# A change to a kernel

A Trainium2 kernel in raw Bass for eight cores. Each change is traced through the code before it is run; then its result is given, and at the end why.

## The inputs

From the reference program:

~~~python
kernel_name = 'mk_conv_preact_d2_conv_nchw256_r2_b7f186'
~~~

The reference program's inputs, by name, type and shape, before any split over the cores:

~~~text
x: float32 [16, 128, 56, 56]
L0_conv_ke_w: float32 [128, 16, 3, 3]
L0_conv_ke_g: float32 [128]
L0_conv_ke_b: float32 [128]
L0_conv_em1_w: float32 [64, 128, 1, 1]
L0_conv_em1_g: float32 [64]
L0_conv_em1_b: float32 [64]
L0_conv_em2_w: float32 [144, 32, 1, 1]
L0_conv_em2_bias: float32 [144]
L0_conv_gn_g: float32 [144]
L0_conv_gn_b: float32 [144]
L0_conv_c1_w: float32 [128, 64, 1, 1]
L0_conv_c1_g: float32 [128]
L0_conv_c1_b: float32 [128]
L0_conv_bn_g: float32 [128]
L0_conv_bn_b: float32 [128]
L0_conv_se1_w: float32 [64, 128, 1, 1]
L0_conv_se1_bias: float32 [64]
L0_conv_se_g: float32 [64]
L0_conv_se_b: float32 [64]
L0_conv_se2_w: float32 [256, 64, 1, 1]
L0_conv_se2_bias: float32 [256]
L1_conv_offset_w: float32 [18, 128, 3, 3]
L1_conv_offset_b: float32 [18]
L1_conv_deform_w: float32 [128, 128, 3, 3]
L1_conv_gn_gamma: float32 [128]
L1_conv_gn_beta: float32 [128]
~~~

## The kernel

This version passes the check below. Parts that the changes do not touch are left out, as marked.

~~~python
from contextlib import ExitStack
from itertools import groupby
import numpy as np
import concourse.bass as bass
from concourse import mybir
from concourse.alu_op_type import AluOpType as ALU
ACT = mybir.ActivationFunctionType
F32 = mybir.dt.float32
F32R = mybir.dt.float32r
BF16 = mybir.dt.bfloat16
I32 = mybir.dt.int32
C = 128
CORES = 8
IMAGES = 2
HW = 56
PIX = HW * HW
PADW = HW + 2
TAPS = 9
ROWS = 8
CHUNKS = HW // ROWS
CPX = ROWS * HW
EPS = 1e-5
BN_SCALE = float(np.float32(1.0) / np.sqrt(np.float32(1.0 + EPS)))
HID = 64
SP = 8
# ... lines 26 to 29 left out
TILES = (HW - WIN) // TSTEP + 1
EDGE = WIN - REACH - 1
SRC = WIN * WIN
START = [0] + [EDGE + TSTEP * i for i in range(TILES - 2)] + [HW - EDGE]
SIZE = [EDGE] + [TSTEP] * (TILES - 2) + [EDGE]
ORDER = list(range(TILES - 2)) + [TILES - 1, TILES - 2]
AXES = 2
OFFCH = AXES * TAPS
REP = 32
CROWS = 5
OFFK = 3 * REP + CROWS
OFF_ROUNDS = ((0, 1, 2, 3), (4, 5, 6))
QUARTER = 32
QUARTERS = C // QUARTER
COLS = 3
STAGED = COLS * QUARTER
# ... lines 46 to 49 left out
SLOW_SRC = SLOW_ROWS * HW
# ... lines 51 to 82 left out
        rows = range(START[ORDER[s]], START[ORDER[s]] + SIZE[ORDER[s]])
# ... lines 84 to 107 left out
def hats_at(g, t):
# ... lines 109 to 111 left out
    first = [q] if q % (TILES * TAPS) == 0 else []
    return first + ([q + 1] if (q + 1) % (TILES * TAPS) else [])
# ... lines 114 to 124 stand in the diff
    out = []
    if c < CHUNKS:
        out += [("ke", n, c, row) for row in range(COLS)] + [("k", n, c), ("c1", n, c), ("v", n, c)]
# ... lines 128 to 136 left out
def work_order():
    ke = lambda n, c: [("ke", n, c, row) for row in range(COLS)] + [("k", n, c)]
    c1 = lambda n, c: [("c1", n, c), ("v", n, c)]
    em1 = lambda n, c: [("em1", n, c), ("h", n, c)]
    em2 = lambda n, c: [("em2", n, c), ("w_stats", n, c)]
    tap = lambda n, c, *ps: [("tap", n, c, p) for p in ps]
    out = [("x_stats", 0), ("x_mean", 0), ("x_scale", 0), ("x_norm", 0), ("x_stats", 1), ("x_mean", 1), ("x_scale", 1),
           ("keep_clock", 10)]
    for c in range(CHUNKS + 2):
        turn = part_b_pieces(0, c)
        if c == 0:
            turn += [*em1(0, 0), ("keep_clock", 8)]
        elif c == 1:
# ... lines 150 to 158 stand in the diff
        rest += ke(1, s)[:1] if conv else []
        rest += [("w_stats", 1, s - 3)] if s >= 3 else []
        rest += ke(1, s)[1:2] if conv else []
# ... lines 162 to 169 left out
    for u in range(CHUNKS * TAPS):
# ... lines 171 to 174 left out
        while rest and spent * (CHUNKS - 1) * TAPS <= u * total:
            spent += cost.get(rest[0][0], 0)
# ... lines 177 to 187 stand in the diff
        early += [("y_relu", 1, c - 1)] if c else []
    steps = len(OFF_ROUNDS) * TAPS
    for u in range(steps):
# ... lines 191 to 200 stand in the diff
    def at(s, t, *stages):
        beside.setdefault((s, t), []).extend(stages)
    for i in range(len(OFF_ROUNDS)):
# ... lines 204 to 244 left out
ORDER_OF_WORK = work_order()
ORDER_PLACE = {stage: i for i, stage in enumerate(ORDER_OF_WORK)}
SMALLS = ("x_mean", "w_mean", "rows", "hidden", "logits", "x1_mean", "d_mean", "far")
SMALL = {stage: i for i, stage in enumerate(stage for stage in ORDER_OF_WORK if stage[0] in SMALLS)}
ROOTS = ("x_scale", "w_scale", "x1_scale", "d_scale")
ROOT = {stage: i for i, stage in enumerate(stage for stage in ORDER_OF_WORK if stage[0] in ROOTS)}
def bank_uses():
    places, latest, taken, held = {}, {}, {}, set()
    beside_deform = [0]
    def take(use, *banks):
        before = []
        for b in banks:
            if latest.get(b) is not None and latest[b] not in before:
                before.append(latest[b])
            latest[b] = use
            taken[b] = len(places)
        places[use] = banks, before
# ... lines 262 to 264 left out
    def ring(use):
# ... lines 266 to 268 left out
        take(use, b)
        return b
# ... lines 271 to 277 stand in the diff
            take(("c1", *at), 2 if at[0] == 0 else 4)
        elif stage == "em1":
# ... lines 280 to 308 left out
BANKS = bank_uses()
class Steps:
    def __init__(self, sem, per):
        self.sem, self.per = sem, per
    def value(self, image, k):
        return image * self.per + k
def build(nc, dram):
    x_d, out_d = dram["x"], dram["out"]
    ctx = ExitStack()
    with ctx:
        def sb(name, shape, dt=F32, scope=ctx):
            return scope.enter_context(nc.sbuf_tensor(name, shape, dt))
        def sem(name, per=0):
            s = ctx.enter_context(nc.semaphore(name))
            return Steps(s, per)
        ident = sb("ident", [C, C])
        pair_avg = sb("pair_avg", [C, C])
        gsel = sb("gsel_sb", [C, C])
        ones = sb("ones_sb", [C, C])
# ... lines 328 to 334 left out
        inv_hi = sb("inv_hi", [C, TAPS, C], F32R)
        inv_lo = sb("inv_lo", [C, TAPS, C], F32R)
# ... lines 337 to 341 left out
        gn3 = sb("gn3", [C, 3, TAPS])
# ... lines 343 to 350 left out
        y_im = sb("y_im", [C, PIX])
# ... lines 352 to 357 left out
        st = sb("st", [C, CHUNKS, 6])
# ... lines 359 to 370 left out
        gw = sb("gw", [C, 3, TAPS])
        sums = sb("sums", [C, 2, IMAGES, CHUNKS])
        gap = sb("gap", [C, 4])
        att = sb("att", [C, 8])
# ... lines 375 to 385 left out
        S = sb("S", [C, s_edge + s_mid])
# ... lines 387 to 390 left out
        x_of = x_0, x_1
        xp_of = xp_0, xp
        vp_of = vp_0, vp
        h_of = h_0, h_im
        k_of = d_im, k_im
        y_of = xp_0[:].rearrange("p h w -> p (h w)")[:, 0:PIX], y_im
# ... lines 397 to 402 left out
        parts_of = (parts_view(d_im[:, 0:3 * CPX]), parts_view(y_im[:, PIX // 2:PIX // 2 + 3 * CPX]))
        rests_of = tuple(ap.rearrange("p (r q) -> p r q", r=rounds)
# ... lines 405 to 411 stand in the diff
        slow_g = S[0:SLOW_SRC, 0:SLOW_CHUNKS * C].rearrange("p (u c) -> p u c", c=C)
        slow_S = gT[0:SLOW_SRC].rearrange("p j c -> p (j c)")[:, 0:2 * CPX].rearrange("p (a q) -> p a q", a=2)
        pair = [ctx.enter_context(nc.psum_tensor(f"pair{i}", [C, 2, 512], F32)) for i in range(4)]
        bank = [pair[i // 2][:, i % 2, :] for i in range(8)]
        small = bank[7]
# ... lines 417 to 419 left out
        x_in = [[sem(f"x_in_{n}_{i}") for i in range(2)] for n in range(IMAGES)]
        coords_in = sem("coords_in")
        out_stored = sem("out_stored")
        pool_set = sem("pool_set")
        vecs_set = sem("vecs_set")
# ... lines 425 to 434 stand in the diff
        x_moments_ready = sem("x_moments_ready")
        x1_moments_ready = sem("x1_moments_ready")
# ... lines 437 to 452 left out
        h_read = sem("h_read", CHUNKS)
        h_ready = sem("h_ready", CHUNKS)
# ... lines 455 to 472 stand in the diff
        off_rest = sem("off_rest", rounds)
        off_mid = sem("off_mid", rounds)
        off_ready = sem("off_ready", rounds)
# ... lines 476 to 511 left out
            return im[:, t // 3 + c * ROWS:t // 3 + c * ROWS + ROWS, t % 3:t % 3 + HW]
        def chunk(im, c, n=C):
# ... lines 514 to 524 stand in the diff
            assert SIZE[b] == TSTEP or at == 0
            return S[0:SRC, at:at + TAPS * SIZE[b] * HW].rearrange("p (t r w) -> p t r w", t=TAPS, w=HW)
# ... lines 527 to 533 left out
        def part_of(i, p):
            rows = SIZE[band_of(i)]
# ... lines 536 to 551 left out
        def of(n, i):
            first = n % IMAGES * 4 + i
# ... lines 554 to 559 left out
        assert STAGED <= C and NORM_ROWS * NORM_PIECES == HW
        def slow_small(m):
# ... lines 562 to 574 stand in the diff
            def load_x(n):
                for i, (lo, hi) in enumerate(((0, HALF * CPX), (HALF * CPX, PIX))):
                    sp.dma_start(x_of[n][:, lo:hi], x_d[n][:, lo:hi]).then_inc(x_in[n][i].sem, 16)
# ... lines 578 to 633 left out
        def _(pool):
# ... lines 635 to 640 left out
            def root(n, i, kind):
                pool.wait_ge(gn_var.sem, i + 1)
                pool.tensor_tensor(rstd[:, of(n, kind)], var[:, of(n, kind)], half_neg[:], ALU.pow
                                   ).then_inc(gn_rstd.sem, 1)
# ... lines 645 to 658 stand in the diff
                if s == 0 and k == 0:
                    pool.wait_ge(xp1_ready.sem, xp1_ready.value(d + 1, 0))
# ... lines 661 to 664 left out
                for j in range(len(group(k))):
                    last = pool.tensor_copy(
                        win[:, w % 2, j * SRC:(j + 1) * SRC].rearrange("p (r w) -> p r w", w=WIN),
                        xp1_of[d][:, y:y + WIN, x + TSTEP * j:x + TSTEP * j + WIN])
                last.then_inc(win_copied.sem, 1)
            def clear_offsets(n):
# ... lines 671 to 691 stand in the diff
                    offsets_split(pool, pool, *at, parts_of[at[0]], rests_of[at[0]])
                elif stage_name == "r_clear":
# ... lines 694 to 718 left out
        def _(act):
            act.wait_ge(pool_set.sem, N_POOL)
            nc.scalar.activation(idle[:, 0:1], half_neg[:], ACT.Relu)
            def normalise_x(n):
                act.wait_ge(xp_scale.sem, n + 1)
                for rows in (slice(0, FIRST_ROWS[n]), slice(FIRST_ROWS[n], HW)):
                    nc.scalar.activation(inner(xp_of[n])[:, rows, :], rows3(x_of[n][:])[:, rows, :], ACT.Identity,
                                         scale=rstd[:, of(n, GN_X)], bias=shift[:, of(n, 0)]
# ... lines 727 to 732 stand in the diff
                                     ).then_inc(xp1_ready.sem, 1)
            def k_relu(n, c):
# ... lines 735 to 738 left out
                nc.scalar.activation(chunk(k_of[n], c), bank[BANKS["ke", n, c][0][0]][:, 0:CPX], ACT.Relu, scale=bns[:, 0:1],
                                     bias=vec("ke_b"), accum_out=sums[:, 0, n, c:c + 1]).then_inc(k_ready.sem, 1)
            def v_scale(n, c):
# ... lines 742 to 747 stand in the diff
                z = bank[BANKS["em1", n, c][0][0]][:, 0:CPX]
                nc.scalar.activation(chunk(h_of[n], c), z, ACT.Relu, scale=bns[:, 2:3], bias=vec("em1_b"))
                if u >= 2:
                    act.wait_ge(h_ready.sem, u - 1)
# ... lines 752 to 760 stand in the diff
                nc.scalar.activation(chunk(y_of[n], i), chunk(y_of[n], i), ACT.Copy, scale=att[:, 0:1]).then_inc(y_scaled.sem, 1)
            def offsets_first(n, i, place, parts):
                rows = len(OFF_ROUNDS[i]) * REP
# ... lines 764 to 769 stand in the diff
                n = SIZE[b] * SIZE[j]
                act.wait_ge(slot_mm.sem, SLOT["sample", i, k] + 1)
                src = bank[BANKS["sample", i, k][0][0]][:, 0:nt * n].rearrange("p (t q) -> p t q", t=nt)
                at = SIZE[b] * START[j]
                nc.scalar.activation(samples_of(i)[:, t0:t0 + nt, at:at + n], src, ACT.Copy,
                                     scale=1.0 if i < ACT_CUTS else -1.0).then_inc(slot_read.sem, 1)
            def read_conv(i, p):
                b = band_of(i)
                _, n, rows = part_of(i, p)
                got = bank[BANKS["conv", i, p][0][0]][:, 0:n]
                to = rows3(d_of[i // TILES])[:, START[b]:START[b] + rows, :]
# ... lines 781 to 814 left out
            def exponentials(n):
                act.wait_ge(logit_ready.sem, n + 1)
                nc.scalar.activation(att[:, 4:6], att[:, 2:4], ACT.Exp).then_inc(exp_ready.sem, 1)
# ... lines 818 to 821 left out
            for stage_name, *at in ORDER_OF_WORK:
# ... lines 823 to 825 left out
                    k_relu(*at)
                elif stage_name == "v":
# ... lines 828 to 837 stand in the diff
                    normalise_x1(at[0], x_of[at[0]], xp1_of[at[0]])
                elif stage_name == "off_split":
# ... lines 840 to 874 left out
        def _(dve):
# ... lines 876 to 885 left out
            def chain(steps, image, first=0):
                count = [first]
                def link(ins):
                    count[0] += 1
                    ins.then_inc(steps.sem, 1)
                    dve.wait_ge(steps.sem, steps.value(image, count[0]))
                return link
# ... lines 893 to 921 left out
            def h_low(n, c):
                u = n * CHUNKS + c
                dve.wait_ge(h_read.sem, u + 1)
                rest = chunk(h_of[n], c)[HID:C]
                nc.vector.tensor_tensor(rest, h_full[:, u % 2, :], rest, ALU.subtract).then_inc(h_ready.sem, 1)
            def w_stats(n, c):
# ... lines 928 to 930 left out
                nc.vector.bn_stats(st2[:, c, :], bank[second][last_tap, 0:CPX]).then_inc(em2_read.sem, 1)
            def w_moments(n):
# ... lines 933 to 940 left out
                nc.vector.tensor_tensor(mvw2[:, 2:3], mvw2[:, 0:1], mvw2[:, 0:1], ALU.mult).then_inc(w_moments_ready.sem, 1)
            def w_var(n):
                group_var(chain(w_chain, n, 2), n, SMALL["w_mean", n], ROOT["w_scale", n], GN_W)
            def w_scale(n):
                link = chain(w_chain, n, 4)
                j = ROOT["w_scale", n]
                gs, _ = norm_small(j)
                dve.wait_ge(gn_rstd.sem, j + 1)
# ... lines 949 to 973 stand in the diff
                    dve.wait_ge(v_ready.sem, v_ready.value(n, CHUNKS))
# ... lines 975 to 997 stand in the diff
                nc.vector.tensor_reduce(gap[:, 0:1], sums[:, 0, n, :], AX, ALU.add)
                link(nc.vector.tensor_reduce(gap[:, 1:2], sums[:, 1, n, :], AX, ALU.add))
                nc.vector.tensor_scalar(gap[:, 2:3], gap[:, 0:1], gap[:, 1:2], 1.0 / PIX, ALU.add, ALU.mult
                                        ).then_inc(gap_ready.sem, 1)
            def attention_hidden(n):
                i = SMALL["hidden", n]
                dve.wait_ge(small_mm.sem, i + 1)
                nc.vector.tensor_scalar(se_t[:, 0:1], small[0:HID, 0:1], vec("se1_bias", HID), bns[0:HID, 4:5],
                                        ALU.add, ALU.mult).then_inc(small_read.sem, 1)
                dve.wait_ge(small_read.sem, i + 1)
                nc.vector.tensor_scalar(se_t[:, 1:2], se_t[:, 0:1], vec("se_b", HID), 0.0, ALU.add, ALU.max
                                        ).then_inc(t_ready.sem, 1)
            def attention_logits(n):
# ... lines 1011 to 1014 left out
                nc.vector.tensor_tensor(att[:, 0:2], small[:, 0:2], vecs[:, b0:b0 + 2], ALU.add).then_inc(small_read.sem, 1)
                dve.wait_ge(small_read.sem, i + 1)
# ... lines 1017 to 1019 left out
            def attention_weights(n):
                link = chain(att_chain, n, 2)
# ... lines 1022 to 1024 left out
                link(nc.vector.tensor_scalar(att[:, 0:2], att[:, 4:6], att[:, 7:8], None, ALU.mult))
            def x1_sum(n, i):
# ... lines 1027 to 1041 stand in the diff
                gs, _ = norm_small(j)
                group_var(chain(x1_chain, n, 2), n, i, j, GN_X1)
                dve.wait_ge(gn_rstd.sem, j + 1)
                nc.vector.tensor_scalar(shift[:, of(n, 1)], gs[:, 0:1], rstd[:, of(n, GN_X1)], -1.0, ALU.mult, ALU.mult
# ... lines 1046 to 1051 stand in the diff
            def offsets_rest(n, i, place, parts, rests):
                rows = len(OFF_ROUNDS[i]) * REP
                dve.wait_ge(off_hi.sem, off_hi.value(n, i + 1))
                nc.vector.scalar_tensor_tensor(rests[0:rows, i, :], place[0:rows, 0:CPX], vec("offset_b", rows), parts[0:rows, 0, i, :],
                                               ALU.add, ALU.subtract).then_inc(off_rest.sem, 1)
            def offsets_reach(n, i, parts):
                rows = len(OFF_ROUNDS[i]) * REP
# ... lines 1059 to 1061 left out
            def far_most():
# ... lines 1063 to 1067 left out
            def far_flag():
                i = SMALL["far",]
                dve.wait_ge(small_mm.sem, i + 1)
                nc.vector.tensor_copy(flag_f[:], small[0:1, 0:1]).then_inc(small_read.sem, 1)
# ... lines 1072 to 1116 left out
            def d_norm(n, i, j):
                link = chain(d_chain, n, 1)
# ... lines 1119 to 1123 left out
                nc.vector.tensor_tensor(shift[:, of(n, 3)], vec("gn_beta"), tmp, ALU.subtract).then_inc(d_scale.sem, 1)
            def final_sum(n, i):
# ... lines 1126 to 1140 stand in the diff
                    normalise_x1(at[0], x_of[at[0]], xp1_of[at[0]])
                elif stage_name == "x1_scale":
                    x1_scale(*at, SMALL["x1_mean", at[0]], ROOT[here])
# ... lines 1144 to 1150 stand in the diff
                    d_norm(*at, SMALL["d_mean", at[0]], ROOT[here])
                elif stage_name == "finish" and at[0] == IMAGES - 1:
                    final_sum(*at)
            dve.wait_ge(flag_set.sem, 1)
            with dve.If(dve.value_load(flag_i[0:1, 0:1], min_val=0, max_val=C) > 0):
                for m in range(IMAGES):
# ... lines 1157 to 1169 left out
                    for c in range(CHUNKS):
# ... lines 1171 to 1184 left out
                        nc.vector.bn_stats(std[:, c, :], bank[5][:, 0:CPX]).then_inc(slow_stats.sem, 1)
# ... lines 1186 to 1189 left out
        def _(pe):
            mm = nc.tensor.matmul
            def bank_free(*use):
                for kind, *at in BANKS[use][1]:
                    if kind in SMALLS:
                        pe.wait_ge(small_read.sem, SMALL[(kind, *at)] + 1)
                    elif kind == "ke":
                        pe.wait_ge(k_ready.sem, k_ready.value(at[0], at[1] + 1))
                    elif kind == "c1":
                        pe.wait_ge(v_ready.sem, v_ready.value(at[0], at[1] + 1))
                    elif kind == "em1":
                        pe.wait_ge(h_read.sem, h_read.value(at[0], at[1] + 1))
                    elif kind == "em2":
# ... lines 1203 to 1208 stand in the diff
                        pe.wait_ge(p_ready.sem, at[0] + 1)
                    elif kind == "sources":
                        pe.wait_ge(win_read.sem, at[0] + 1)
                    else:
                        pe.wait_ge(slot_read.sem, SLOT[(kind, *at)] + 1)
            def keep_clock(times):
                for _ in range(times):
                    mm(bank[0][:, 0:C], pair_avg[:], pair_avg[:], start=True, stop=True)
            def group_mean(kind, ready, image):
                pe.wait_ge(ready.sem, image + 1)
                mm(small[:, 0:3], pair_avg[:], mv[:, kind, :], start=True, stop=True).then_inc(small_mm.sem, 1)
            def kernel_mean(n):
                pe.wait_ge(w_moments_ready.sem, n + 1)
                mm(small[:, 0:3], gsel[:], mvw[:], start=True, stop=False)
# ... lines 1223 to 1229 stand in the diff
                    bank_free("ke", n, c)
                g = next(i for i, cs in enumerate(KE_GROUPS[n]) if c in cs)
# ... lines 1232 to 1234 left out
                place = bank[BANKS["ke", n, c][0][0]]
                for i in range(QUARTERS):
                    seen = stage[KE_BUFFER[n][g]][:, i, :].rearrange("p (h w) -> p h w", w=PADW)[:, top:top + ROWS, 0:HW]
                    last = mm(place[i * QUARTER:(i + 1) * QUARTER, 0:CPX], ke_w[:, i, row, :], seen,
                              start=row == 0, stop=row == COLS - 1)
                if row == COLS - 1:
                    last.then_inc(ke_mm.sem, 1)
            def c1(n, c):
                bank_free("c1", n, c)
                pe.wait_ge(xp_ready.sem, xp_ready.value(n + 1, 0))
                mm(bank[BANKS["c1", n, c][0][0]][:, 0:CPX], c1_w[:], shifted(xp_of[n], 4, c), start=True, stop=True
                   ).then_inc(c1_mm.sem, 1)
            def em1(n, c):
                bank_free("em1", n, c)
                pe.wait_ge(k_ready.sem, k_ready.value(n, c + 1))
                o = bank[BANKS["em1", n, c][0][0]][:, 0:CPX]
                mm(o, em1_w[:, 0, :], shifted(xp_of[n], 4, c), start=True, stop=False)
                mm(o, em1_w[:, 1, :], chunk(k_of[n], c), start=False, stop=True).then_inc(em1_mm.sem, 1)
            def em2(n, c):
                bank_free("em2", n, c)
                pe.wait_ge(h_ready.sem, h_ready.value(n, c + 1))
                first, second = BANKS["em2", n, c][0]
                for o, cols in ((bank[first][:, 0:CPX], slice(0, C)), (bank[second][last_tap, 0:CPX], slice(C, None))):
                    mm(o, em2_hi[:, cols], chunk(h_of[n], c), start=True, stop=False)
                    last = mm(o, em2_lo[:, cols], chunk(h_of[n], c), start=False, stop=True)
                last.then_inc(em2_mm.sem, 1)
# ... lines 1261 to 1268 stand in the diff
                mm(place, inv_lo[:, TAP_ORDER[p], :], chunk(h_of[n], c), start=False, stop=True).then_inc(we_mm.sem, 1)
            def attention_hidden(n):
                pe.wait_ge(gap_ready.sem, n + 1)
                mm(small[0:HID, 0:1], se1_w[:], gap[:, 2:3], start=True, stop=True).then_inc(small_mm.sem, 1)
            def attention_logits(n):
# ... lines 1274 to 1279 stand in the diff
                for j, c in enumerate(OFF_ROUNDS[i]):
                    last = mm(place[j * REP:(j + 1) * REP, 0:CPX], off_w[:, t, :], shifted(x, t, c),
                              start=t == 0, stop=t == TAPS - 1)
                if t == TAPS - 1:
                    last.then_inc(off_mm.sem, 1)
# ... lines 1285 to 1315 left out
            def step(g, t):
# ... lines 1317 to 1336 left out
                    convolution(*share)
                if g < BANDS and t in WIN_AT:
# ... lines 1339 to 1345 stand in the diff
            for stage_name, *at in ORDER_OF_WORK:
                if (stage_name, *at) == ("off", 0, 0, 0):
# ... lines 1348 to 1414 left out
        first = g * per % QUARTER
# ... lines 1416 to 1418 left out
    em1 = np.zeros((C, 2, HID), f)
# ... lines 1420 to 1496 left out
~~~

## The check

Each version is built for the chip and then run in the instruction-level simulator with its race detector on. The run must end, and the outputs must be finite and agree with the reference within bounds. A version can fail by a data race, a semaphore race, a deadlock, NaN or inf, wrong values, a read of memory that it has not written, or a refusal by the build. The simulator fills memory that was never written with NaN and refuses most reads of bytes that still belong to an earlier tile.

## Change 1, to the kernel above

~~~diff
--- before.py
+++ after.py
@@ -114,11 +114,23 @@
 RING, CONV_WORK = ring_uses()
 SLOT = {use: i for i, use in enumerate(use for step in RING for at in step for use in at)}
 TAP_ORDER = (0, 5, 6, 7, 8, 1, 2, 3, 4)
-PAIR_FIRST, PAIR_SECOND = (1, 3), (2, 4)
-PAIR_ADDED = (3, 5)
-ADDS = TAPS - 1 - len(PAIR_FIRST)
+PAIRS, LAST_PAIRS = ((1, 2, 3), (3, 4, 5)), ((1, 2, 3), (3, 4, 5), (5, 6, 7), (7, 8, 8))
+ADDS = TAPS - 1 - len(PAIRS)
+IMAGE_ADDS = (CHUNKS - 1) * ADDS + TAPS - 1 - len(LAST_PAIRS)
+IMAGE_PAIRS = (CHUNKS - 1) * len(PAIRS) + len(LAST_PAIRS)
+def pairs_of(c):
+    return LAST_PAIRS if c == CHUNKS - 1 else PAIRS
+def second_of(c, p):
+    return next((j for j, pair in enumerate(pairs_of(c)) if pair[1] == p), None)
+def added_at(c):
+    pairs = {first: at for first, _, at in pairs_of(c)}
+    return [(p, pairs.get(p, p)) for p in range(1, TAPS) if second_of(c, p) is None]
+def sums_to(c):
+    return min((c + 1) * ADDS, IMAGE_ADDS)
 EARLY = 3
 BESIDE_OFF = 3
+ROW_BANKS = ((7, 3, 6), (7, 6, 7))
+BY_PE = (1, 3, 5)
 FINISH = CHUNKS
 ACT_CUTS = CHUNKS - EARLY
 def part_b_pieces(n, c):
@@ -150,9 +162,9 @@
             turn = [stage for stage in turn if stage[0] not in ("em1", "h")] + [("x_norm", 1)]
         out += turn
     k = ke(1, 0) + ke(1, 1)
-    out += [("w_moments", 0), *k[0:4], ("w_mean", 0), ("w_var", 0), ("w_scale", 0), ("diag", 0, 0), *c1(1, 0), *k[4:6]]
-    out += [("rows", 0, 0), ("diag", 0, 1), ("weights", 0, 0), *k[6:8], ("rows", 0, 1), ("diag", 0, 2), ("weights", 0, 1)]
-    out += [*c1(1, 1), ("rows", 0, 2), ("weights", 0, 2), *em1(1, 0), ("h_low", 1, 0)]
+    out += [("w_moments", 0), *k[0:4], ("w_mean", 0), ("w_var", 0), ("w_scale", 0), *[("diag", 0, p) for p in range(3)]]
+    out += [*c1(1, 0), *k[4:6], *[("rows", 0, p) for p in range(3)], ("weights", 0, 0), ("weights", 0, 1), ("w_low", 0, 0)]
+    out += [("weights", 0, 2), ("w_low", 0, 1), ("w_low", 0, 2), *k[6:8], *c1(1, 1), *em1(1, 0), ("h_low", 1, 0)]
     rest = []
     for s in range(2, CHUNKS + 2):
         conv, mixed = s < CHUNKS, s <= CHUNKS
@@ -177,11 +189,14 @@
             out += [rest.pop(0)]
     out += [*rest, ("w_stats", 1, CHUNKS - 1)]
     out += [("w_moments", 1), ("w_mean", 1), ("y_relu", 0, CHUNKS - 1), ("gap", 0), ("w_var", 1), ("hidden", 0), ("w_scale", 1)]
-    out += [("logits", 0), ("exp", 0), ("att", 0), ("keep_clock", 30)]
-    out += [("x1_sum", 0, i) for i in range(CHUNKS + 2)]
-    out += [("x1_moments", 0), ("x1_mean", 0), ("keep_clock", 18), ("x1_scale", 0)]
+    out += [("logits", 0), ("exp", 0), ("att", 0), ("keep_clock", 8), ("x1_diag", 0)]
+    out += [("x1_mm", 0, c) for c in BY_PE]
+    for c in range(0, CHUNKS, 2):
+        out += [("x1_dve", 0, c)]
+        out += [("x1_dve", 0, c - 1)] if c else []
+    out += [("x1_moments", 0), ("x1_mean", 0), ("keep_clock", 14), ("x1_scale", 0)]
     out += [("x1_norm", 0, i) for i in range(NORM_PIECES)]
-    out += [("r_clear", 0), ("diag", 1, 0), ("diag", 1, 1), ("diag", 1, 2)]
+    out += [("r_clear", 0), *[("diag", 1, p) for p in range(3)]]
     early = []
     for c in range(EARLY):
         early += tap(1, c, *range(TAPS))
@@ -191,10 +206,11 @@
         i, t = divmod(u, TAPS)
         out += [("off", 0, i, t)]
         if u < BESIDE_OFF:
-            out += [("rows", 1, u), ("weights", 1, u)]
-        else:
-            beside_off = steps - BESIDE_OFF
-            out += early[(u - BESIDE_OFF) * len(early) // beside_off:(u + 1 - BESIDE_OFF) * len(early) // beside_off]
+            out += [("rows", 1, u), ("weights", 1, u), ("w_low", 1, u)]
+        elif u % 2:
+            beside_off = (steps - BESIDE_OFF + 1) // 2
+            v = (u - BESIDE_OFF) // 2
+            out += early[v * len(early) // beside_off:(v + 1) * len(early) // beside_off]
         if t == TAPS - 1:
             out += [("off_split", 0, i)]
     beside = {}
@@ -271,7 +287,9 @@
     step = None
     for stage, *at in ORDER_OF_WORK:
         if stage in SMALLS:
-            take((stage, *at), 7)
+            take((stage, *at), ROW_BANKS[at[0]][at[1]] if stage == "rows" else 7)
+        elif stage == "x1_mm":
+            take((stage, *at), BY_PE.index(at[1]))
         elif stage == "ke" and at[2] == 0:
             take(("ke", *at[:2]), at[1] % 2 if at[0] == 0 else 0)
         elif stage == "c1":
@@ -405,7 +423,7 @@
                          for ap in (d_im[:, 3 * CPX:(3 + rounds) * CPX], k_im[:, 0:rounds * CPX]))
         h_full = y_im[HID:C, 0:2 * CPX].rearrange("p (t q) -> p t q", t=2)
         diag = y_im[:, 2 * CPX:2 * CPX + TAPS * C].rearrange("p (t c) -> p t c", t=TAPS)
-        w_full = y_im[:, 2 * CPX + TAPS * C:2 * CPX + (TAPS + 3) * C].rearrange("p (t c) -> p t c", t=3)
+        w_full = y_im[:, 2 * CPX + TAPS * C:2 * CPX + (TAPS + 6) * C].rearrange("p (b t c) -> p b t c", b=2, t=3)
         slow_x = sampled[:, s_edge:s_edge + CPX]
         slow_y = sampled[:, s_edge + CPX:s_edge + 3 * CPX].rearrange("p (a q) -> p a q", a=2)
         slow_samp = sampled[:, 0:s_edge].rearrange("p (t q) -> p t q", t=TAPS)
@@ -425,10 +443,10 @@
         small_mm = sem("small_mm")
         small_read = sem("small_read")
         x_chain = sem("x_chain", 4)
-        w_chain = sem("w_chain", 7)
+        w_chain = sem("w_chain", 6)
         x1_chain = sem("x1_chain", 4)
-        y_scaled = sem("y_scaled", CHUNKS)
-        x1_part = sem("x1_part", CHUNKS)
+        y_scaled = sem("y_scaled")
+        x1_part = sem("x1_part")
         d_chain = sem("d_chain", 5)
         att_chain = sem("att_chain", 5)
         far_chain = sem("far_chain")
@@ -455,18 +473,23 @@
         em2_mm = sem("em2_mm", CHUNKS)
         em2_read = sem("em2_read", CHUNKS)
         diag_ready = sem("diag_ready", 3)
+        gw_ready = sem("gw_ready")
         w_first = sem("w_first", 3)
         w_ready = sem("w_ready", 3)
         we_mm = sem("we_mm", CHUNKS * TAPS)
         prod_ready = sem("prod_ready", CHUNKS * TAPS)
-        pair_ready = sem("pair_ready", CHUNKS * len(PAIR_ADDED))
-        added = sem("added", CHUNKS * ADDS)
+        pair_ready = sem("pair_ready", IMAGE_PAIRS)
+        added = sem("added", IMAGE_ADDS)
         y_ready = sem("y_ready", CHUNKS)
         gap_ready = sem("gap_ready", 1)
         t_ready = sem("t_ready", 1)
         logit_ready = sem("logit_ready", 1)
         exp_ready = sem("exp_ready", 1)
-        x1_ready = sem("x1_ready", CHUNKS)
+        x1_ready = sem("x1_ready")
+        x1_half = sem("x1_half")
+        x1_mm = sem("x1_mm")
+        x1_kept = sem("x1_kept")
+        att_diag = sem("att_diag")
         r_cleared = sem("r_cleared", 1)
         off_mm = sem("off_mm", rounds)
         off_hi = sem("off_hi", rounds)
@@ -514,11 +537,11 @@
             return im[0:n, c * CPX:(c + 1) * CPX]
         def rows3(ap):
             return ap.rearrange("p (r w) -> p r w", w=HW)
-        PROD_SLOTS = CHUNKS - len(PAIR_ADDED)
+        PROD_SLOTS = CHUNKS - len(PAIRS)
         def prod(n, i):
             return shifted(prod_of[n], 4, i)
-        def add_of(p):
-            return PAIR_FIRST.index(p) if p in PAIR_FIRST else p - 3
+        def add_of(c, p):
+            return [product for product, _ in added_at(c)].index(p)
         def s_of(g):
             b = band_of(g)
             at = 0 if g % 2 == 0 else s_edge
@@ -562,13 +585,16 @@
             return len(SMALL) + 2 * m
         def slow_root(m):
             return len(ROOT) + 2 * m
+        def offsets_third(engine, ops, n, i, parts, rests):
+            rows = len(OFF_ROUNDS[i]) * REP
+            second, third, rest = parts[0:rows, 1, i, :], parts[0:rows, 2, i, :], rests[0:rows, i, :]
+            engine.wait_ge(off_mid.sem, off_mid.value(n, i + 1))
+            ops.tensor_tensor(third, rest, second, ALU.subtract).then_inc(off_ready.sem, 1)
         def offsets_split(engine, ops, n, i, parts, rests):
             rows = len(OFF_ROUNDS[i]) * REP
-            second, third, rest = parts[0:rows, 1, i, :], parts[0:rows, 2, i, :], rests[0:rows, i, :]
             engine.wait_ge(off_rest.sem, off_rest.value(n, i + 1))
-            ops.tensor_copy(second, rest).then_inc(off_mid.sem, 1)
-            engine.wait_ge(off_mid.sem, off_mid.value(n, i + 1))
-            ops.tensor_tensor(third, rest, second, ALU.subtract).then_inc(off_ready.sem, 1)
+            ops.tensor_copy(parts[0:rows, 1, i, :], rests[0:rows, i, :]).then_inc(off_mid.sem, 1)
+            offsets_third(engine, ops, n, i, parts, rests)
         block = ctx.enter_context(nc.Block())
         @block.sync
         def _(sp):
@@ -645,14 +671,22 @@
             def take_wait(i):
                 pool.tensor_tensor(idle[:, i % 4:i % 4 + 1], half_neg[:], half_neg[:], ALU.mult)
             def add(n, c, j):
-                if j < len(PAIR_ADDED):
-                    pool.wait_ge(pair_ready.sem, pair_ready.value(n, c * len(PAIR_ADDED) + j + 1))
+                if j < len(pairs_of(c)):
+                    pool.wait_ge(pair_ready.sem, pair_ready.value(n, c * len(PAIRS) + j + 1))
                 else:
-                    pool.wait_ge(prod_ready.sem, prod_ready.value(n, c * TAPS + j + 4))
+                    pool.wait_ge(prod_ready.sem, prod_ready.value(n, c * TAPS + added_at(c)[j][0] + 1))
                 if j:
                     pool.wait_ge(added.sem, added.value(n, c * ADDS + j))
                 y = rows3(chunk(y_of[n], c))
                 pool.tensor_tensor(y, y, prod(n, (c * ADDS + j) % PROD_SLOTS), ALU.add).then_inc(added.sem, 1)
+            def h_low(n, c, sums):
+                u = n * CHUNKS + c
+                pool.wait_ge(h_read.sem, u + 1)
+                if sums:
+                    pool.wait_ge(added.sem, sums)
+                rest = chunk(h_of[n], c)[HID:C]
+                pool.tensor_tensor(rest, h_full[:, u % 2, :], rest, ALU.subtract).then_inc(h_ready.sem, 1)
+                pool.wait_ge(h_ready.sem, u + 1)
             def windows(g, k):
                 w = WIN_GROUPS * g + k
                 d, s = divmod(g, TILES)
@@ -671,21 +705,24 @@
                 pool.wait_ge(xp1_ready.sem, xp1_ready.value(n + 1, 0))
                 pool.memset(R_of[n][0:3 * REP, :], 0.0).then_inc(r_cleared.sem, 1)
             def x1_first(n, i):
-                pool.wait_ge(y_scaled.sem, y_scaled.value(n, i + 1))
+                pool.wait_ge(y_scaled.sem, i + 1)
                 pool.tensor_tensor(chunk(x_of[n], i), chunk(x_of[n], i), chunk(y_of[n], i), ALU.add).then_inc(x1_part.sem, 1)
             def final_sum(n, i, d, x):
                 pool.wait_ge(d_ready.sem, d_ready.value(n, i + 1))
                 pool.tensor_tensor(chunk(d, i), chunk(d, i), chunk(x, i), ALU.add).then_inc(y2_ready.sem, 1)
+            sums = 0
             kinds = {"x_scale": GN_X, "w_scale": GN_W, "x1_scale": GN_X1, "d_scale": GN_D}
             for stage_name, *at in ORDER_OF_WORK:
                 if stage_name in kinds:
                     root(at[0], ROOT[(stage_name, *at)], kinds[stage_name])
                 elif stage_name == "tap":
                     n, c, p = at
-                    if p in PAIR_ADDED:
-                        add(n, c, PAIR_ADDED.index(p))
-                    if p >= PAIR_ADDED[-1]:
-                        add(n, c, add_of(p))
+                    for j, (_, turn) in enumerate(added_at(c)):
+                        if turn == p:
+                            add(n, c, j)
+                            sums += 1
+                elif stage_name == "h_low" and at[0]:
+                    h_low(*at, sums)
                 elif stage_name == "x1_sum" and at[1] < CHUNKS:
                     x1_first(*at)
                 elif stage_name == "off_split" and at[0]:
@@ -727,6 +764,8 @@
                                          ).then_inc(xp_ready.sem, 1)
             def normalise_x1(n, x, to):
                 act.wait_ge(xp1_scale.sem, n + 1)
+                if n == 0:
+                    act.wait_ge(x1_kept.sem, len(BY_PE))
                 r = slice(0, NORM_ROWS)
                 nc.scalar.activation(inner(to)[:, r, :], rows3(x[:])[:, r, :], ACT.Identity,
                                      scale=rstd[:, of(n, GN_X1)], bias=shift[:, of(n, 1)]
@@ -742,6 +781,15 @@
                 act.wait_ge(c1_mm.sem, c1_mm.value(n, c + 1))
                 nc.scalar.activation(shifted(vp_of[n], 4, c), rows3(bank[BANKS["c1", n, c][0][0]][:, 0:CPX]), ACT.Identity,
                                      scale=bns[:, 1:2], bias=vec("c1_b")).then_inc(v_ready.sem, 1)
+            def w_diag(n, part):
+                if part == 0:
+                    act.wait_ge(gw_ready.sem, n + 1)
+                for t in range(3 * part, 3 * part + 3):
+                    last = nc.scalar.activation(diag[:, t, :], ident[:], ACT.Copy, scale=gw[:, 0, t:t + 1])
+                last.then_inc(diag_ready.sem, 1)
+            def weights_high(n, part):
+                act.wait_ge(small_read.sem, SMALL["rows", n, part] + 1)
+                nc.scalar.activation(inv_hi[:, 3 * part:3 * part + 3, :], w_full[:, part % 2], ACT.Copy).then_inc(w_first.sem, 1)
             def h_relu(n, c):
                 u = n * CHUNKS + c
                 act.wait_ge(em1_mm.sem, u + 1)
@@ -752,9 +800,17 @@
                 nc.scalar.activation(h_full[:, u % 2, :], z[HID:C], ACT.Relu, scale=bns[HID:C, 2:3],
                                      bias=vec("em1_b")[HID:C]).then_inc(h_read.sem, 1)
             def y_relu(n, c):
-                act.wait_ge(added.sem, added.value(n, (c + 1) * ADDS))
+                act.wait_ge(added.sem, added.value(n, sums_to(c)))
                 nc.scalar.activation(chunk(y_of[n], c), chunk(y_of[n], c), ACT.Relu, scale=bns[:, 3:4],
                                      bias=vec("bn_b"), accum_out=sums[:, 1, n, c:c + 1]).then_inc(y_ready.sem, 1)
+            def x1_diag(n):
+                act.wait_ge(att_chain.sem, att_chain.value(n + 1, 0))
+                for j in range(2):
+                    nc.scalar.activation(diag[:, j, :], ident[:], ACT.Copy, scale=att[:, j:j + 1]).then_inc(att_diag.sem, 1)
+            def x1_keep(n, c):
+                i = BY_PE.index(c)
+                act.wait_ge(x1_mm.sem, i + 1)
+                nc.scalar.activation(chunk(x_of[n], c), bank[BANKS["x1_mm", n, c][0][0]][:, 0:CPX], ACT.Copy).then_inc(x1_kept.sem, 1)
             def y_scale(n, i):
                 if i == 0:
                     act.wait_ge(att_chain.sem, att_chain.value(n + 1, 0))
@@ -764,6 +820,9 @@
                 act.wait_ge(off_mm.sem, off_mm.value(n, i + 1))
                 nc.scalar.activation(parts[0:rows, 0, i, :], place[0:rows, 0:CPX], ACT.Identity,
                                      bias=vec("offset_b", rows)).then_inc(off_hi.sem, 1)
+                if n == 0:
+                    act.wait_ge(off_rest.sem, off_rest.value(n, i + 1))
+                    nc.scalar.activation(parts[0:rows, 1, i, :], rests_of[0][0:rows, i, :], ACT.Copy).then_inc(off_mid.sem, 1)
             def read_sample(i, k):
                 b = band_of(i)
                 j, t0, nt = pieces(SIZE[b])[k]
@@ -828,10 +887,18 @@
                     v_scale(*at)
                 elif stage_name == "h":
                     h_relu(*at)
+                elif stage_name == "diag":
+                    w_diag(*at)
+                elif stage_name == "weights":
+                    weights_high(*at)
                 elif stage_name == "y_relu":
                     y_relu(*at)
                 elif stage_name == "exp":
                     exponentials(*at)
+                elif stage_name == "x1_diag":
+                    x1_diag(*at)
+                elif stage_name == "x1_mm":
+                    x1_keep(*at)
                 elif stage_name == "x1_sum" and at[1] < CHUNKS:
                     y_scale(*at)
                 elif stage_name == "x1_norm" and at[1] == 0:
@@ -949,25 +1016,24 @@
                 nc.vector.tensor_scalar(gw[:, 0, :], gn3[:, 0, :], rstd[:, of(n, GN_W)], None, ALU.mult)
                 link(nc.vector.tensor_scalar(gw[:, 2, :], gn3[:, 2, :], gs[:, 0:1], None, ALU.subtract))
                 link(nc.vector.tensor_tensor(gw[:, 2, :], gw[:, 2, :], gw[:, 0, :], ALU.mult))
-                link(nc.vector.tensor_tensor(gw[:, 1, :], gw[:, 2, :], gn3[:, 1, :], ALU.add))
-            def w_diag(n, part):
-                for t in range(3 * part, 3 * part + 3):
-                    last = nc.vector.tensor_scalar(diag[:, t, :], ident[:], gw[:, 0, t:t + 1], None, ALU.mult)
-                last.then_inc(diag_ready.sem, 1)
+                nc.vector.tensor_tensor(gw[:, 1, :], gw[:, 2, :], gn3[:, 1, :], ALU.add).then_inc(gw_ready.sem, 1)
             def weights(n, part):
+                i = SMALL["rows", n, part]
                 taps = slice(3 * part, 3 * part + 3)
-                i = SMALL["rows", n, part]
+                rows = bank[BANKS["rows", n, part][0][0]]
                 dve.wait_ge(small_mm.sem, i + 1)
-                if n or part:
-                    dve.wait_ge(w_ready.sem, w_ready.value(n, part))
+                if n or part >= 2:
+                    dve.wait_ge(w_ready.sem, w_ready.value(n, part - 1))
                 nc.vector.tensor_tensor(
-                    w_full.rearrange("p t (g s) -> p t g s", s=SP), small[:, 0:3 * C].rearrange("p (t g s) -> p t g s", t=3, s=SP),
+                    w_full[:, part % 2].rearrange("p t (g s) -> p t g s", s=SP),
+                    rows[:, 0:3 * C].rearrange("p (t g s) -> p t g s", t=3, s=SP),
                     em2_w[:].rearrange("p (t g) -> p t g", t=TAPS)[:, taps, :].unsqueeze(3).broadcast_to([C, 3, KGROUPS, SP]),
                     ALU.mult).then_inc(small_read.sem, 1)
-                dve.wait_ge(small_read.sem, i + 1)
-                nc.vector.tensor_copy(inv_hi[:, taps, :], w_full).then_inc(w_first.sem, 1)
+            def weights_low(n, part):
+                taps = slice(3 * part, 3 * part + 3)
                 dve.wait_ge(w_first.sem, w_first.value(n, part + 1))
-                nc.vector.tensor_tensor(inv_lo[:, taps, :], w_full, inv_hi[:, taps, :], ALU.subtract).then_inc(w_ready.sem, 1)
+                nc.vector.tensor_tensor(inv_lo[:, taps, :], w_full[:, part % 2], inv_hi[:, taps, :], ALU.subtract
+                                        ).then_inc(w_ready.sem, 1)
             def tap(n, c, p):
                 t, u = TAP_ORDER[p], c * TAPS + p
                 if u == 0:
@@ -975,23 +1041,25 @@
                 dve.wait_ge(we_mm.sem, we_mm.value(n, u + 1))
                 if p == 0:
                     to = rows3(chunk(y_of[n], c))
-                elif p in PAIR_SECOND:
-                    if c:
-                        dve.wait_ge(pair_ready.sem, pair_ready.value(n, (c - 1) * len(PAIR_ADDED) + PAIR_SECOND.index(p) + 1))
-                    to = prod(n, PROD_SLOTS + PAIR_SECOND.index(p))
+                elif second_of(c, p) is not None:
+                    pairs_before = c * len(PAIRS) + second_of(c, p)
+                    if pairs_before >= len(PAIRS):
+                        dve.wait_ge(pair_ready.sem, pair_ready.value(n, pairs_before - len(PAIRS) + 1))
+                    to = prod(n, PROD_SLOTS + pairs_before % len(PAIRS))
                 else:
-                    i = c * ADDS + add_of(p)
+                    i = c * ADDS + add_of(c, p)
                     if i >= PROD_SLOTS:
                         dve.wait_ge(added.sem, added.value(n, i - PROD_SLOTS + 1))
                     to = prod(n, i % PROD_SLOTS)
                 place = bank[BANKS["tap", n, u][0][0]]
                 nc.vector.scalar_tensor_tensor(to, rows3(place[:, 0:CPX]), gw[:, 1, t:t + 1],
                                                shifted(vp_of[n], t, c), ALU.add, ALU.mult).then_inc(prod_ready.sem, 1)
-                if p in PAIR_ADDED:
-                    j = PAIR_ADDED.index(p)
-                    dve.wait_ge(prod_ready.sem, prod_ready.value(n, c * TAPS + PAIR_SECOND[j] + 1))
-                    first = prod(n, (c * ADDS + j) % PROD_SLOTS)
-                    nc.vector.tensor_tensor(first, first, prod(n, PROD_SLOTS + j), ALU.add).then_inc(pair_ready.sem, 1)
+                for j, (first, second, turn) in enumerate(pairs_of(c)):
+                    if turn == p:
+                        dve.wait_ge(prod_ready.sem, prod_ready.value(n, c * TAPS + second + 1))
+                        sum_to = prod(n, (c * ADDS + add_of(c, first)) % PROD_SLOTS)
+                        nc.vector.tensor_tensor(sum_to, sum_to, prod(n, PROD_SLOTS + j % len(PAIRS)), ALU.add
+                                                ).then_inc(pair_ready.sem, 1)
             def attention_gap(n):
                 link = chain(att_chain, n)
                 dve.wait_ge(y_ready.sem, y_ready.value(n, CHUNKS))
@@ -1027,15 +1095,31 @@
                 x = x_of[n]
                 if 1 <= i <= CHUNKS:
                     c = i - 1
-                    dve.wait_ge(x1_part.sem, x1_part.value(n, c + 1))
+                    dve.wait_ge(x1_part.sem, c + 1)
                     nc.vector.scalar_tensor_tensor(chunk(x, c), chunk(k_of[n], c), att[:, 1:2], chunk(x, c), ALU.mult, ALU.add
                                                    ).then_inc(x1_ready.sem, 1)
                 if i >= 2:
                     c = i - 2
-                    dve.wait_ge(x1_ready.sem, x1_ready.value(n, c + 1))
+                    dve.wait_ge(x1_ready.sem, CHUNKS - len(BY_PE) + c + 1)
                     last = nc.vector.bn_stats(st[:, c, :], chunk(x, c))
                     if c == CHUNKS - 1:
                         chain(x1_chain, n)(last)
+            def x1_dve(c):
+                x = x_of[0]
+                if c in BY_PE:
+                    dve.wait_ge(x1_kept.sem, BY_PE.index(c) + 1)
+                    last = nc.vector.bn_stats(st[:, c, :], chunk(x, c))
+                else:
+                    i = c // 2
+                    nc.vector.scalar_tensor_tensor(chunk(x, c), chunk(y_of[0], c), att[:, 0:1], chunk(x, c), ALU.mult, ALU.add
+                                                   ).then_inc(x1_half.sem, 1)
+                    dve.wait_ge(x1_half.sem, i + 1)
+                    nc.vector.scalar_tensor_tensor(chunk(x, c), chunk(k_of[0], c), att[:, 1:2], chunk(x, c), ALU.mult, ALU.add
+                                                   ).then_inc(x1_ready.sem, 1)
+                    dve.wait_ge(x1_ready.sem, i + 1)
+                    last = nc.vector.bn_stats(st[:, c, :], chunk(x, c))
+                if c == BY_PE[-1]:
+                    chain(x1_chain, 0)(last)
             def x1_moments(n):
                 moments(chain(x1_chain, n, 1), st[:], MV_X1, x1_moments_ready)
             def x1_scale(n, i, j):
@@ -1046,6 +1130,8 @@
                                         ).then_inc(xp1_scale.sem, 1)
             def normalise_x1(n, x, to):
                 dve.wait_ge(xp1_scale.sem, n + 1)
+                if n == 0:
+                    dve.wait_ge(x1_kept.sem, len(BY_PE))
                 r = slice(NORM_ROWS, HW)
                 nc.vector.tensor_scalar(inner(to)[:, r, :], rows3(x[:])[:, r, :], rstd[:, of(n, GN_X1)], shift[:, of(n, 1)],
                                         ALU.mult, ALU.add).then_inc(xp1_ready.sem, 1)
@@ -1126,15 +1212,17 @@
                 d = d_of[n]
                 dve.wait_ge(d_ready.sem, d_ready.value(n, i + 1))
                 nc.vector.tensor_tensor(chunk(d, i), chunk(d, i), chunk(x_of[n], i), ALU.add).then_inc(y2_ready.sem, 1)
-            stages = {"x_stats": x_stats, "x_scale": x_scale, "h_low": h_low, "w_stats": w_stats,
-                      "w_moments": w_moments, "w_var": w_var, "w_scale": w_scale, "diag": w_diag, "weights": weights, "tap": tap,
+            stages = {"x_stats": x_stats, "x_scale": x_scale, "w_stats": w_stats,
+                      "w_moments": w_moments, "w_var": w_var, "w_scale": w_scale, "weights": weights, "w_low": weights_low, "tap": tap,
                       "gap": attention_gap, "hidden": attention_hidden, "logits": attention_logits,
-                      "att": attention_weights, "x1_sum": x1_sum, "x1_moments": x1_moments, "far_most": far_most, "far_flag": far_flag,
+                      "att": attention_weights, "x1_sum": x1_sum, "x1_dve": lambda n, c: x1_dve(c), "x1_moments": x1_moments, "far_most": far_most, "far_flag": far_flag,
                       "step": step, "d_moments": d_moments}
             for stage_name, *at in ORDER_OF_WORK:
                 here = (stage_name, *at)
                 if stage_name in stages:
                     stages[stage_name](*at)
+                elif stage_name == "h_low" and at[0] == 0:
+                    h_low(*at)
                 elif here == ("x_norm", 0):
                     prepare()
                 elif stage_name == "x1_norm" and at[1]:
@@ -1144,7 +1232,7 @@
                 elif stage_name == "off_split":
                     offsets_rest(*at, bank[BANKS[("off", *at)][0][0]], parts_of[at[0]], rests_of[at[0]])
                     if at[0] == 0:
-                        offsets_split(dve, nc.vector, *at, parts_of[0], rests_of[0])
+                        offsets_third(dve, nc.vector, *at, parts_of[0], rests_of[0])
                 elif stage_name == "off_reach":
                     offsets_reach(*at, parts_of[at[0]])
                 elif stage_name == "d_scale":
@@ -1203,6 +1291,8 @@
                         pe.wait_ge(em2_read.sem, em2_read.value(at[0], at[1] + 1))
                     elif kind == "tap":
                         pe.wait_ge(prod_ready.sem, prod_ready.value(at[0], at[1] + 1))
+                    elif kind == "x1_mm":
+                        pe.wait_ge(x1_kept.sem, BY_PE.index(at[1]) + 1)
                     elif kind == "off":
                         pe.wait_ge(off_rest.sem, off_rest.value(at[0], at[1] + 1))
                     elif kind == "hats":
@@ -1223,7 +1313,8 @@
                 mm(small[:, 0:3], gsel[last_tap], mvw2, start=False, stop=True).then_inc(small_mm.sem, 1)
             def kernel_rows(n, part):
                 pe.wait_ge(diag_ready.sem, diag_ready.value(n, part + 1))
-                mm(small[:, 0:3 * C], ones[:], diag[:, 3 * part:3 * part + 3, :].rearrange("p t c -> p (t c)"), start=True, stop=True
+                place = bank[BANKS["rows", n, part][0][0]]
+                mm(place[:, 0:3 * C], ones[:], diag[:, 3 * part:3 * part + 3, :].rearrange("p t c -> p (t c)"), start=True, stop=True
                    ).then_inc(small_mm.sem, 1)
             def ke(n, c, row):
                 if row == 0:
@@ -1261,8 +1352,9 @@
             def tap(n, c, p):
                 u = c * TAPS + p
                 bank_free("tap", n, u)
+                if u < TAPS:
+                    pe.wait_ge(w_ready.sem, w_ready.value(n, TAP_ORDER[p] // 3 + 1))
                 if u == 0:
-                    pe.wait_ge(w_ready.sem, w_ready.value(n, 3))
                     pe.wait_ge(h_ready.sem, h_ready.value(n, CHUNKS))
                 place = bank[BANKS["tap", n, u][0][0]][:, 0:CPX]
                 mm(place, inv_hi[:, TAP_ORDER[p], :], chunk(h_of[n], c), start=True, stop=False)
@@ -1274,6 +1366,14 @@
                 pe.wait_ge(t_ready.sem, n + 1)
                 mm(small[:, 0:1], se2_w[:, 0, :], se_t[:, 1:2], start=True, stop=True)
                 mm(small[:, 1:2], se2_w[:, 1, :], se_t[:, 1:2], start=True, stop=True).then_inc(small_mm.sem, 1)
+            def x1_sums(n, c):
+                bank_free("x1_mm", n, c)
+                place = bank[BANKS["x1_mm", n, c][0][0]][:, 0:CPX]
+                mm(place, ident[:], chunk(x_of[n], c), start=True, stop=False)
+                pe.wait_ge(att_diag.sem, 1)
+                mm(place, diag[:, 0, :], chunk(y_of[n], c), start=False, stop=False)
+                pe.wait_ge(att_diag.sem, 2)
+                mm(place, diag[:, 1, :], chunk(k_of[n], c), start=False, stop=True).then_inc(x1_mm.sem, 1)
             def offsets(n, i, t, x, place):
                 if i == 0 and t == 0:
                     pe.wait_ge(xp1_ready.sem, xp1_ready.value(n + 1, 0))
@@ -1339,7 +1439,7 @@
                     transposes(g, WIN_AT.index(t))
             stages = {"ke": ke, "c1": c1, "em1": em1, "em2": em2, "rows": kernel_rows, "w_mean": kernel_mean, "tap": tap,
                       "hidden": attention_hidden, "logits": attention_logits, "far": far_count, "step": step,
-                      "keep_clock": keep_clock}
+                      "x1_mm": x1_sums, "keep_clock": keep_clock}
             means = {"x_mean": (MV_X, x_moments_ready), "x1_mean": (MV_X1, x1_moments_ready),
                      "d_mean": (MV_D, d_moments_ready)}
             pe.wait_ge(pair_in.sem, 16)
~~~

### Trace

1. Hunks in order.
- Constants: `PAIRS`, `LAST_PAIRS`, `IMAGE_ADDS`, `IMAGE_PAIRS`, `ROW_BANKS`, `BY_PE`.
- Work order: diag/rows/weights regrouped; `w_low`, `x1_diag`, `x1_mm`, `x1_dve` added; early taps only on odd `u`.
- `bank_uses`: rows on (7,3,6) and (7,6,7); `x1_mm` on banks 0, 1, 2.
- `w_full` doubled inside `y_im`.
- Semaphores: `w_chain` 6, `gw_ready`, `x1_*`, `att_diag`, new periods.
- `offsets_split` split, with the second part on ACT for image 0.
- Pool: `add`, `h_low` for image 1, `sums`.
- ACT: `w_diag`, `weights_high`, `x1_diag`, `x1_keep`.
- DVE: `weights`, `weights_low`, `tap`, `x1_dve`.
- PE: `kernel_rows`, `tap` waits, `x1_sums`.

2. Pair counts. `ADDS` = 9-1-2 = 6. For c<6, `added_at` gives (1,3),(3,5),(5,5),(6,6),(7,7),(8,8), which is six. For c=6 it gives (1,3),(3,5),(5,7),(7,8), which is four. `IMAGE_ADDS` = 36+4 = 40 and `IMAGE_PAIRS` = 12+4 = 16. `sums_to(6)` = min(42,40) = 40, so `y_relu` waits for a reachable value. Image 1 starts at 40 and 16, equal to the semaphore periods.

3. Can a product slot be overwritten early? `PROD_SLOTS` = 5. At c=0, p=8: i=5, slot 0, wait `added` ≥ 1. At c=6, p=7: i=39, slot 4, wait `added` ≥ 35, so add 34, the slot's last reader, is done. Second products use slots 5 and 6. For c=6, p=8, `pairs_before` = 15 and the wait is `pair_ready` ≥ 14, after pair 13, the previous user of slot 6. Pair 13 was issued at turn 5, so there is no cycle. The pair add waits `prod_ready` up to its second product, which follows the first on DVE. The last pair (7,8,8) waits for product 8, issued just before it. Pool's add j=3 there waits `pair_ready` 16, the last increment.

4. `h_low` on Pool. `sums = 0` in the Pool function is local to it; the `sums` tensor used by ACT and DVE belongs to other functions, so those keep the tensor. The printed Pool lines never index the tensor; Pool's left-out lines cannot be checked. `sums` counts Pool's own earlier adds, so the wait on `added` is attainable. Could `h_ready` be met by the wrong engine at the change of image? DVE makes increments 1 to 7 and Pool 8 to 14. Pool's u=7 waits `h_read` ≥ 8, which follows PE's `em1(1,0)`. PE issues that after `w_mean(0)`, which waits on moments of all image 0 `em2`, and `em2(0,6)` already needed `h_ready` ≥ 7. Increment 8 is therefore after 7. Pool then waits on its own value before going on. `h_full` is reused by ACT only after `h_ready` ≥ u-1, which covers the reader of u-2.

5. `w_full` extent: 896 + 15·128 = 2816 floats, within 3136. Buffer 0 holds parts 0 and 2, buffer 1 part 1. `weights(0,2)` waits `w_ready` ≥ 1: `w_low(0,0)` has read buffer 0, and it waited on ACT's `w_first` ≥ 1, so both readers are done. For n=1, part 0 the wait is 3-1 = 2, yet the last reader of buffer 0 is `w_low(0,2)`, increment 3. Is that a gap? PE's tap at p=2 uses tap 6 and waits `w_ready` ≥ 3, and DVE's tap waits `we_mm` after it. DVE thus already stands behind increment 3; the gap closes transitively.

6. Weights and scalars. PE's first nine taps wait 1, 2, 3 as `TAP_ORDER` 0, 5, 6 demands, and later taps follow. Image 1's rewrites of `inv_hi` and `inv_lo` come after DVE saw all image 0 `we_mm`. `w_chain` now has 2+2+2 = 6 links, matching its period. The final `gw[:, 1, :]` goes to `gw_ready`; ACT waits on it, then PE rows and DVE `weights` follow, which also covers DVE's later reads of `gw`.

7. Rows banks. `kernel_rows` prints no `bank_free`. For image 0, banks 3 and 6 had users in image 0's convolutions; `diag_ready` follows `w_moments`, hence all reads of `em1` and `em2`. Image 1's prior uses are ke in bank 0 and c1 in bank 4. Image 1 puts rows(1,2) on bank 7 after rows(1,0), with `diag_ready` already satisfied, so a guard must come from the PE dispatch at lines 1348 to 1414, left out. The earlier version also had all three diag parts ready before rows shared bank 7. Whether bank 6 is free of `off` accumulation lies in lines 280 to 308, left out.

8. `x1_mm`. PE writes banks 0, 1, 2 after `bank_free`. It reads x before any writer of odd chunks, then waits `att_diag` 1 and 2 in turn. These are ACT's in-order increments after `att_chain` ≥ 5. `start=True` is only on the first matmul of each bank, so no open group loses its bits, by the Trainium skill's PSUM page. ACT copies out after `x1_mm` i+1. `diag` in `y_im` is rewritten by ACT for image 1 only after `x1_keep` saw all three, so PE has read it. keep_clock(14) rewrites bank 0 without a guard, but PE waits `x1_moments_ready` first, and DVE waited `x1_kept` 1, 2, 3. ACT has read the bank by then. The dtype of `xp_0` beside fp32 `diag` is on left-out lines.

9. `x1_dve` order: 0, 2, 1, 4, 3, 6, 5. The last is `BY_PE[-1]` = 5, so `x1_chain` gets its one link last. `x1_ready` gains 4 in image 0; image 1 waits 4+c+1, correct. `y_scaled` and `x1_part` serve only image 1, from 0. `normalise_x1` for image 0 waits `x1_kept` ≥ 3, covering PE's reads of y in `xp_0`.

10. Offsets, image 0: DVE `off_rest`, then ACT `off_mid`, then DVE `offsets_third`. Pool's third `off_mid` needs `off_rest` 3, issued by DVE after it waited for 2, so increments are ordered. Early taps: odd u from 3 to 17 gives v = 0..7 with `beside_off` = 8, so all are emitted. tap(1,2,0) writes `y_im` 896 to 1344 over `diag` only after rows(1,2) were consumed by DVE.

11. No printed line gives a failure. The riskiest new access is rows placed in banks 3 and 6, closed for image 0 by `pe.wait_ge(diag_ready.sem, diag_ready.value(n, part + 1))` and its chain. Image 1's bank 6 is the residual risk. The forecast is a pass.

Verdict before the run: it passes the check (chance of passing: 77 in 100).

### Result

The version passed the check. It also gave the right result on a Trainium2 chip.

## Why change 1 passed

A near version failed with a data race:

~~~text
PsumBankConflict: PSUM bank conflict (core 0): Activation READ(pair0) and the earlier DVE READ(pair0) both use PSUM bank 0, partitions 0-31, and nothing orders them: the earlier instruction is DVE instruction #206 and engine Activation is only synchronized with DVE instructions through #199.
Prior Instruction I-10692 : DVE BNStats wait:S[x1_mm]>=1 out=[dt.float32@st_set+6:[[42, 128], [1, 6]]] in=[dt.float32@pair0_set:[[1024, 128], [1, 448]]] 
Current Instruction I-1246 : ACT Activation wait:S[x1_mm]>=1 out=[dt.float32@x_0_set+448:[[3136, 128], [1, 448]]] in=[dt.float32@pair0_set:[[1024, 128], [1, 448]], 0, 1, 0] func=ActivationFunctionType.Copy  update:S[x1_kept]++1
~~~

From that version to this one:

~~~diff
--- before.py
+++ after.py
@@ -1108,6 +1108,6 @@
                 x = x_of[0]
                 if c in BY_PE:
-                    dve.wait_ge(x1_mm.sem, BY_PE.index(c) + 1)
-                    last = nc.vector.bn_stats(st[:, c, :], bank[BANKS["x1_mm", 0, c][0][0]][:, 0:CPX])
+                    dve.wait_ge(x1_kept.sem, BY_PE.index(c) + 1)
+                    last = nc.vector.bn_stats(st[:, c, :], chunk(x, c))
                 else:
                     i = c // 2
@@ -1294,5 +1294,4 @@
                     elif kind == "x1_mm":
                         pe.wait_ge(x1_kept.sem, BY_PE.index(at[1]) + 1)
-                        pe.wait_ge(x1_moments_ready.sem, 1)
                     elif kind == "off":
                         pe.wait_ge(off_rest.sem, off_rest.value(at[0], at[1] + 1))
~~~

The place that could most easily have broken is the new `x1_mm` sum, which PE leaves in PSUM banks 0, 1 and 2 and which two engines want: ACT to copy it to `x_of`, DVE for its statistics. In this version only ACT reads the bank. `x1_keep` waits `x1_mm`, copies, and increments `x1_kept`; DVE's `x1_dve` waits `dve.wait_ge(x1_kept.sem, BY_PE.index(c) + 1)` and runs `bn_stats` on `chunk(x, c)` in SBUF.

The near version had DVE wait `x1_mm` and read `bank[BANKS["x1_mm", 0, c][0][0]]`. The message shows that pair: DVE BNStats I-10692 and ACT Activation I-1246 both wait `S[x1_mm]>=1` and both read `pair0`, bank 0, with no order between them. Two reads suffice: the PSUM page of the Trainium skill says that any two engines on one bank and quadrant at once collide, ScalarE and VectorE reads included.

The move also leaves ACT as the bank's last reader, so the printed `pe.wait_ge(x1_kept.sem, BY_PE.index(at[1]) + 1)` in `bank_free` is enough for the next use that calls `bank_free` (`keep_clock`, which does not, stands behind PE's wait on `x1_moments_ready`, as step 8 says), and the near version's extra wait on `x1_moments_ready` could go.

The trace in hindsight. Steps 8 and 9 carry the deciding part: ACT alone reads the three banks, and DVE waits `x1_kept` 1, 2, 3. Step 8 did not say that two readers of one bank would themselves collide, which was the near fault. The recount agrees: 40 adds and 16 pairs per image, `w_full` ending at 2816 of 3136 floats, six `w_chain` links, and four `x1_ready` increments in image 0. Step 7 left image 1's second use of bank 7 and its bank 6 to left-out lines, and step 8 left the matmul dtype there; step 4 left Pool's use of `sums` there too. The simulator pass settles these doubts for the simulator, and the chip run gave the right result.

To carry over. When a change lets a second engine use a matmul result in PSUM, check that the two engines' accesses to that bank are ordered even if both only read, and that the bank's next writer waits for the last reader.
